# A change to a kernel

A Trainium2 kernel in Tile. Each change is traced through the code before it is run; then its result is given, and at the end why.

## The inputs

From the reference program:

~~~python
kernel_name = 'mk_seq_postln_d1_jaxref_r4_feef26'
_drawn_inputs = setup_inputs
def setup_inputs(seed: int=0):
    np.random.seed(seed)
    _w = jnp.asarray
    def _L0_attn_setup():
        import jax, jax.numpy as jnp
        import numpy as np
        B, N, C = (8, 1024, 256)
        key = jax.random.key(seed)
        k1, k2, k3 = jax.random.split(key, 3)
        x = jax.random.normal(k1, (B, N, C), dtype=jnp.float32)
        w_qkv = jax.random.normal(k2, (3 * C, C), dtype=jnp.float32) * C ** (-0.5)
        w_conv1 = jax.random.normal(k3, (C,), dtype=jnp.float32) * C ** (-0.5)
        return {'x': x, 'w_qkv': w_qkv, 'w_conv1': w_conv1}
    _L0_attn_in = _L0_attn_setup()
    def _L0_ffn_setup():
        import jax, jax.numpy as jnp
        import numpy as np
        D = 256
        H = 192
        E = 8
        K = 2
        NS = 2
        ROUTE_SCALE = 1.0
        def _gated_mlp(x, w1, w2):
            h = x @ w1.T
            y, g = jnp.split(h, 2, axis=-1)
            return y * jax.nn.silu(g) @ w2.T
        key = jax.random.key(seed)
        ks = jax.random.split(key, 6)
        s = 0.02
        return {'x': jax.random.normal(ks[0], (2, 256, D), jnp.float32), 'gate_w': jax.random.normal(ks[1], (E, D), jnp.float32) * s, 'W1': jax.random.normal(ks[2], (E, 2 * H, D), jnp.float32) * s, 'W2': jax.random.normal(ks[3], (E, D, H), jnp.float32) * s, 'Ws1': jax.random.normal(ks[4], (2 * NS * H, D), jnp.float32) * s, 'Ws2': jax.random.normal(ks[5], (D, NS * H), jnp.float32) * s}
    _L0_ffn_in = _L0_ffn_setup()
    _d = {'L0_attn_x': _L0_attn_in['x'], 'L0_attn_w_qkv': _L0_attn_in['w_qkv'], 'L0_attn_w_conv1': _L0_attn_in['w_conv1'], 'L0_ffn_gate_w': _L0_ffn_in['gate_w'], 'L0_ffn_W1': _L0_ffn_in['W1'], 'L0_ffn_W2': _L0_ffn_in['W2'], 'L0_ffn_Ws1': _L0_ffn_in['Ws1'], 'L0_ffn_Ws2': _L0_ffn_in['Ws2']}
    _x0 = _d['L0_attn_x']
    _d['L0_attn_x'] = jax.random.normal(jax.random.fold_in(jax.random.key(seed), 1), (2, 2048, 256), dtype=_x0.dtype)
    del _x0
    return _d
def setup_inputs(seed=0):
    import zlib
    import numpy as np
    out = dict(_drawn_inputs(seed))
    spreads = {}
    factors = {'L0_ffn_gate_w': 8.0,
     'L0_ffn_W1': 8.0,
     'L0_ffn_W2': 8.0,
     'L0_ffn_Ws1': 2.875,
     'L0_ffn_Ws2': 2.794}
    for name, (base, spread) in spreads.items():
        noise = np.random.default_rng([zlib.crc32(name.encode()), seed]).standard_normal(out[name].shape)
        drawn = base * np.exp(spread * noise) if base else spread * noise
        out[name] = jnp.asarray(drawn.astype(out[name].dtype))
    for name, factor in factors.items():
        out[name] = (out[name] * factor).astype(out[name].dtype)
    return out
~~~

## The kernel

This version passes the check below. Lines that stand in the diff are not repeated here, as marked.

~~~python
from contextlib import ExitStack
import concourse.bass as bass
import concourse.tile as tile
from concourse import mybir
from concourse.bass import IndirectOffsetOnAxis, ds
from concourse._compat import with_exitstack
F32 = mybir.dt.float32
F32R = mybir.dt.float32r
F16 = mybir.dt.float16
I32 = mybir.dt.int32
AF = mybir.ActivationFunctionType
ALU = mybir.AluOpType
AX = mybir.AxisListType
PSUM = bass.MemoryType.PSUM
DRAM = bass.MemoryType.DRAM
P = 128
D = 256
E = 8
H = 192
HS = 384
NBATCH = 2
TPB = 16
NT = NBATCH * TPB
T = NT * P
# ... lines 25 to 66 stand in the diff
    G.affine_select(out=ident, in_=onesf, pattern=[[-1, P]], compare_op=ALU.is_equal,
                    fill=0.0, base=0, channel_multiplier=1)
    ones16 = cst.tile([P, P], F16, name="ones16")
    G.memset(ones16, 1.0)
# ... lines 71 to 192 stand in the diff
        V.tensor_scalar(y.bitcast(I32), v.bitcast(I32), 1, None, ALU.logical_shift_right)
        V.tensor_scalar(y.bitcast(I32), y.bitcast(I32), -1, 0x5F3759DF, ALU.mult, ALU.add)
        for _ in range(3):
# ... lines 196 to 399 stand in the diff
    def l1(b):
        if b % 4 == 0:
            _, vs = nc.values_load_multi_w_load_instructions(
                bexp[0:1, b:b + 4], engines=[mybir.EngineType.PE], min_val=0, max_val=E - 1,
                skip_runtime_bounds_check_because="counted on chip over the 8 experts")
            for j in range(4):
# ... lines 406 to 431 stand in the diff
        st["A", b] = (A, Lo, wb)
    def l2(b):
        A, Lo, wb = st.pop(("A", b))
# ... lines 435 to 453 stand in the diff
            ta(b - 1)
        if 0 <= b + 2 < NBLK:
# ... lines 456 to 496 stand in the diff
    from concourse.bass_utils import run_bass_kernel_spmd
    g = {k: np.asarray(v) for k, v in inputs.items()}
    wqkv = g["L0_attn_w_qkv"]
    arrays = {
        "x": g["L0_attn_x"].reshape(T, D),
        "wq": wqkv[0:D],
        "wkT": wqkv[D:2 * D].T,
        "wv": wqkv[2 * D:3 * D],
        "wvT": wqkv[2 * D:3 * D].T,
        "wc": g["L0_attn_w_conv1"],
        "gwT": g["L0_ffn_gate_w"].T,
        "w1T": g["L0_ffn_W1"].transpose(0, 2, 1),
        "w2T": g["L0_ffn_W2"].transpose(0, 2, 1),
        "ws1T": g["L0_ffn_Ws1"].T,
        "ws2T": g["L0_ffn_Ws2"].T,
    }
    arrays = {k: np.ascontiguousarray(v) for k, v in arrays.items()}
    nc = bacc.Bacc("TRN2", target_bir_lowering=False, num_devices=1)
    args = [nc.dram_tensor(k, v.shape, mybir.dt.from_np(v.dtype), kind="ExternalInput").ap()
            for k, v in arrays.items()]
    res = nc.dram_tensor("res", (T, D), F32, kind="ExternalOutput").ap()
    with tile.TileContext(nc) as tc:
        moe_block(tc, *args, res)
    r = run_bass_kernel_spmd(nc, [arrays], core_ids=[0])
    return r.results[0]["res"].reshape(NBATCH, TPB * P, D)
~~~

## The check

Each version is built for the chip and then run in the instruction-level simulator with its race detector on. The run must end, and the outputs must be finite and agree with the reference within bounds. A version can fail by a data race, a semaphore race, a deadlock, NaN or inf, wrong values, a read of memory that it has not written, or a refusal by the build. The simulator fills memory that was never written with NaN and refuses most reads of bytes that still belong to an earlier tile. Tile gives a tile its slot at its first write; tiles of one tag take their slots in the order in which the code first writes them, while other ready work may be reordered; a deadlock over slots is found when the kernel is built.

## Change 1, to the kernel above

~~~diff
--- before.py
+++ after.py
@@ -25,42 +25,54 @@
 NBLK = (2 * T + E * (P - 1)) // P
 NBC = 72
 XW = D + E
-PRE = 5
-MAGIC = 12582912.0
+RND = 12582912.0
+G4 = 4
+GN = 8
+PRE = 10
+MID = (12, 36)
+NACC = 2
 @with_exitstack
 def moe_block(ctx, tc, x, wq, wkT, wv, wvT, wc, gwT, w1T, w2T, ws1T, ws2T, out):
     nc = tc.nc
     V, S, G, TE, SY = nc.vector, nc.scalar, nc.gpsimd, nc.tensor, nc.sync
     cst = ctx.enter_context(tc.tile_pool(name="cst", bufs=1))
     wts = ctx.enter_context(tc.tile_pool(name="wts", bufs=1))
-    rows = ctx.enter_context(tc.tile_pool(name="rows", bufs=33))
-    xTp = ctx.enter_context(tc.tile_pool(name="xTp", bufs=6))
-    small = ctx.enter_context(tc.tile_pool(name="small", bufs=4))
+    rows = ctx.enter_context(tc.tile_pool(name="rows", bufs=1))
+    small = ctx.enter_context(tc.tile_pool(name="small", bufs=2))
     dram = ctx.enter_context(tc.tile_pool(name="dram", bufs=1, space=DRAM))
     ps = ctx.enter_context(tc.tile_pool(name="ps", bufs=2, space=PSUM))
-    def psum(shape, tag, bufs):
-        return ps.tile(shape, F32, tag=tag, name=tag, bufs=bufs)
+    shp = ctx.enter_context(tc.tile_pool(name="shp", bufs=1))
+    def psum(shape, tag):
+        return ps.tile(shape, F32, tag=tag, name=tag, bufs={"t": 2, "h": 3, "y": 2, "i": 1}[tag])
     x1d = dram.tile([T + P, XW], F32, name="x1d")
-    ysd = dram.tile([NBLK * P, D], F32, name="ysd")
-    xr = [rows.tile([P, XW], F32, tag="row", name=f"x{i}") for i in range(NT)]
+    accd = [dram.tile([T + P, D], F32, name=f"acc{k}") for k in range(NACC)]
+    rt_ctx = ExitStack()
+    rt = rt_ctx.enter_context(tc.tile_pool(name="rt", bufs=1))
     pre_ctx = ExitStack()
     pre = pre_ctx.enter_context(tc.tile_pool(name="pre", bufs=1))
-    def load_w(src, name):
-        t = pre.tile([P, 2, D], F32, name=name)
-        SY.dma_start(out=t, in_=src.rearrange("(c p) d -> p c d", p=P))
+    xr = [rows.tile([P, XW], F32, name=f"x{i}") for i in range(NT)]
+    W1 = wts.tile([P, E, 2, 2, 2 * H], F32R, name="W1")
+    W2 = wts.tile([P, E, 4, D], F32R, name="W2")
+    Ws1 = wts.tile([P, 2, 2, 2 * HS], F32R, name="Ws1")
+    Ws2 = wts.tile([P, 3, 2, D], F32R, name="Ws2")
+    def load_x(i):
+        SY.dma_start(out=xr[i][:, 0:D], in_=x[i * P:(i + 1) * P, :])
+    def load_w(src, name, n=D):
+        t = pre.tile([P, 2, n], F32, name=name)
+        SY.dma_start(out=t[:, :, 0:D], in_=src.rearrange("(c p) d -> p c d", p=P))
         return t
     wq_s = load_w(wq, "wq_s")
     wc_s = pre.tile([P, 2], F32, name="wc_s")
     SY.dma_start(out=wc_s, in_=wc.rearrange("(c p) -> p c", p=P))
     for i in range(TPB):
-        (SY if i % 2 else S).dma_start(out=xr[i][:, 0:D], in_=x[i * P:(i + 1) * P, :])
+        load_x(i)
     wkT_s = load_w(wkT, "wkT_s")
     wv_s = load_w(wv, "wv_s")
-    wvT_s = load_w(wvT, "wvT_s")
-    for i in range(TPB, NT):
-        (SY if i % 2 else S).dma_start(out=xr[i][:, 0:D], in_=x[i * P:(i + 1) * P, :])
+    wvT_s = load_w(wvT, "wvT_s", XW)
     gw_s = cst.tile([P, 2, E], F32, name="gw_s")
     SY.dma_start(out=gw_s, in_=gwT.rearrange("(c p) e -> p c e", p=P))
+    for i in range(TPB, NT):
+        load_x(i)
     onesf = cst.tile([P, P], F32, name="onesf")
     G.memset(onesf, 1.0)
     ident = cst.tile([P, P], F32, name="ident")
@@ -71,122 +83,166 @@
     tri16 = cst.tile([P, P], F16, name="tri16")
     G.affine_select(out=tri16, in_=ones16, pattern=[[1, P]], compare_op=ALU.is_gt,
                     fill=0.0, base=0, channel_multiplier=-1)
+    kw = dict(channel_multiplier=0, allow_small_or_imprecise_dtypes=True)
     iop = cst.tile([P, P], F16, name="iop")
-    G.iota(iop, pattern=[[1, P]], base=0, channel_multiplier=0, allow_small_or_imprecise_dtypes=True)
+    G.iota(iop, pattern=[[1, P]], base=0, **kw)
     iob = cst.tile([P, NBC], F32, name="iob")
-    G.iota(iob, pattern=[[1, NBC]], base=0, channel_multiplier=0, allow_small_or_imprecise_dtypes=True)
+    G.iota(iob, pattern=[[1, NBC]], base=0, **kw)
     iob16 = cst.tile([P, NBC], F16, name="iob16")
-    G.iota(iob16, pattern=[[1, NBC]], base=0, channel_multiplier=0, allow_small_or_imprecise_dtypes=True)
+    G.iota(iob16, pattern=[[1, NBC]], base=0, **kw)
     ioe = cst.tile([P, E], F32, name="ioe")
-    G.iota(ioe, pattern=[[-1, E]], base=E, channel_multiplier=0, allow_small_or_imprecise_dtypes=True)
-    tid = cst.tile([P, TPB], F32, name="tid")
-    G.iota(tid, pattern=[[P, TPB]], base=1, channel_multiplier=1, allow_small_or_imprecise_dtypes=True)
+    G.iota(ioe, pattern=[[1, E]], base=0, **kw)
+    ior = cst.tile([P, E], F32, name="ior")
+    G.iota(ior, pattern=[[-1, E]], base=E, **kw)
+    kw["channel_multiplier"] = 1
+    tid16 = rt.tile([P, TPB, NBC], F16, name="tid16")
+    G.iota(tid16, pattern=[[P, TPB], [0, NBC]], base=1, **kw)
     padc = cst.tile([P, 1], F32, name="padc")
-    G.iota(padc, pattern=[[0, 1]], base=T + 1, channel_multiplier=1, allow_small_or_imprecise_dtypes=True)
-    zrow = rows.tile([P, XW], F32, tag="row", name="zrow")
+    G.iota(padc, pattern=[[0, 1]], base=T + 1, **kw)
+    azs = [pre.tile([P, TPB, 32], F32, name=f"azs{k}") for k in range(2)]
+    for t in azs:
+        G.memset(t, 0.0)
+    gwp = cst.tile([P, 2, 32], F32, name="gwp")
+    G.memset(gwp, 0.0)
+    G.tensor_copy(gwp[:, :, 0:E], gw_s)
+    zrow = pre.tile([P, XW], F32, name="zrow")
     G.memset(zrow, 0.0)
-    SY.dma_start(out=x1d[T:T + P, :], in_=zrow)
-    W1 = wts.tile([P, E, 2, 2, 2 * H], F32R, name="W1")
-    W2 = wts.tile([P, E, 4, D], F32R, name="W2")
-    Ws1 = wts.tile([P, 2, 2, 2 * HS], F32R, name="Ws1")
-    Ws2 = wts.tile([P, 3, 2, D], F32R, name="Ws2")
     stg_ctx = ExitStack()
     stg = stg_ctx.enter_context(tc.tile_pool(name="stg", bufs=2))
     def split(dst_hi, dst_lo, raw):
         S.copy(dst_hi, raw)
         G.tensor_tensor(dst_lo, raw, dst_hi.bitcast(F32), ALU.subtract)
-    for c in range(2):
-        r = stg.tile([P, 2 * HS], F32, tag="stg", name="r1")
-        SY.dma_start(out=r, in_=ws1T[c * P:(c + 1) * P, :])
-        split(Ws1[:, c, 0, :], Ws1[:, c, 1, :], r)
-    r = stg.tile([P, 3, D], F32, tag="stg", name="r2")
-    SY.dma_start(out=r, in_=ws2T.rearrange("(c p) d -> p c d", p=P))
-    split(Ws2[:, :, 0, :], Ws2[:, :, 1, :], r)
-    for e in range(E):
-        r = stg.tile([P, 2, 2 * H], F32, tag="stg", name="r3")
-        SY.dma_start(out=r, in_=w1T[e].rearrange("(c p) h -> p c h", p=P))
-        split(W1[:, e, :, 0, :], W1[:, e, :, 1, :], r)
-    for e in range(E):
+    def wload_shared():
+        for c in range(2):
+            for h in range(2):
+                o = slice(h * HS, (h + 1) * HS)
+                r = stg.tile([P, HS], F32, tag="stg", name="r1")
+                SY.dma_start(out=r, in_=ws1T[c * P:(c + 1) * P, o])
+                split(Ws1[:, c, 0, o], Ws1[:, c, 1, o], r)
+        for c in range(3):
+            r = stg.tile([P, D], F32, tag="stg", name="r2")
+            SY.dma_start(out=r, in_=ws2T[c * P:(c + 1) * P, :])
+            split(Ws2[:, c, 0, :], Ws2[:, c, 1, :], r)
+    def wload(e):
+        for c in range(2):
+            r = stg.tile([P, 2 * H], F32, tag="stg", name="r3")
+            SY.dma_start(out=r, in_=w1T[e, c * P:(c + 1) * P, :])
+            split(W1[:, e, c, 0, :], W1[:, e, c, 1, :], r)
         r = stg.tile([P, 2, D], F32, tag="stg", name="r4")
         SY.dma_start(out=r[:, 0, :], in_=w2T[e, 0:P, :])
         SY.dma_start(out=r[0:64, 1, :], in_=w2T[e, P:H, :])
         SY.dma_start(out=r[64:P, 1, :], in_=w2T[e, P:H, :])
         split(W2[:, e, 0:4:2, :], W2[:, e, 1:4:2, :], r)
-    acol = pre.tile([P, NT], F32, name="acol")
-    tok = pre.tile([P, NT], F32, name="tok")
-    avb = [pre.tile([P, D], F32, name=f"avb{b}") for b in range(NBATCH)]
+    tok = cst.tile([P, NT], F32, name="tok")
+    nmean = cst.tile([P, NT], F32, name="nmean")
+    rstd = cst.tile([P, NT], F32, name="rstd")
+    avb = [cst.tile([P, XW], F32, name=f"avb{b}") for b in range(NBATCH)]
+    xg = cst.tile([P, NT, E], F32, name="xg")
+    sgb = cst.tile([P, E], F32, name="sgb")
     def bcast_rows(col, wmat, dst):
-        pt = psum([P, D], "y", 2)
+        n = dst.shape[1]
+        pt = psum([P, n], "y")
         for c in range(2):
             TE.matmul(pt, col[:, c:c + 1].to_broadcast([P, P]), wmat[:, c, :], start=c == 0, stop=c == 1)
         S.copy(dst, pt)
     ub = pre.tile([P, D], F32, name="ub")
     bcast_rows(wc_s, wq_s, ub)
+    def gate_folds():
+        for c in range(2):
+            pt = psum([P, E], "y")
+            for k in range(2):
+                TE.matmul(pt, wv_s[:, k, c * P:(c + 1) * P], gw_s[:, k, :], start=k == 0, stop=k == 1)
+            V.tensor_copy(wvT_s[:, c, D:XW], pt)
+        pt = psum([P, E], "y")
+        for k in range(2):
+            TE.matmul(pt, onesf, gw_s[:, k, :], start=k == 0, stop=k == 1)
+        V.tensor_copy(sgb, pt)
     def dot(i, vec, dst):
-        junk = pre.tile([P, D], F32, tag="junk", name="junk", bufs=2)
+        junk = pre.tile([P, D], F32, tag="junk", name="junk", bufs=1)
         V.scalar_tensor_tensor(junk, xr[i][:, 0:D], 1.0, vec, ALU.mult, ALU.mult, accum_out=dst)
-    def wsum(b, col, dst, scale):
-        pt = [psum([P, 1], "h", 2) for _ in range(2)]
+    def wsum(b, az, dst, scale):
+        pt = psum([P, D], "h")
+        for r in range(TPB // G4):
+            for j in range(G4):
+                k = r * G4 + j
+                TE.matmul(pt[32 * j:32 * j + 32, :], az[:, k, :], xr[b * TPB + k][:, 0:D],
+                          start=r == 0, stop=r == TPB // G4 - 1, tile_position=(0, 32 * j))
+        sp = pre.tile([P, D], F32, tag="wsp", name="wsp")
+        S.copy(sp, pt)
+        pc = psum([P, 2], "y")
+        for c in range(2):
+            TE.matmul(pc[:, c:c + 1], sp[:, c * P:(c + 1) * P], onesf[:, 0:1], start=True, stop=True)
+        V.tensor_scalar(dst, pc, scale, None, ALU.mult)
+    def attention(b):
+        az = azs[0]
         for k in range(TPB):
-            i = b * TPB + k
-            for c in range(2):
-                TE.matmul(pt[c], xr[i][:, c * P:(c + 1) * P], col[:, k:k + 1], start=k == 0, stop=k == TPB - 1)
-        for c in range(2):
-            V.tensor_scalar(dst[:, c:c + 1], pt[c], scale, None, ALU.mult)
-    def attention(b):
-        a = acol[:, b * TPB:(b + 1) * TPB]
-        for k in range(TPB):
-            dot(b * TPB + k, ub, a[:, k:k + 1])
-        s = pre.tile([P, 2], F32, name=f"s{b}")
-        wsum(b, a, s, 1.0 / 16.0)
-        kq = psum([1, D], "y", 2)
+            dot(b * TPB + k, ub, az[:, k, 0:1])
+        a = az[:, :, 0]
+        tk = tok[:, b * TPB:(b + 1) * TPB]
+        V.tensor_tensor(tk, a, a, ALU.subtract)
+        s = small.tile([P, 2], F32, tag="s", name="s")
+        wsum(b, az, s, 1.0 / 16.0)
+        kq = psum([1, D], "y")
         for c in range(2):
             TE.matmul(kq, s[:, c:c + 1], wkT_s[:, c, :], start=c == 0, stop=c == 1)
         m = small.tile([1, 1], F32, tag="m", name="m")
-        V.reduce_max(m, kq, axis=AX.X)
-        V.tensor_scalar(m, m, -1.0, None, ALU.mult)
+        V.reduce_max(m, kq, axis=AX.X, negate=True)
         pr = pre.tile([1, D], F32, tag="pr", name="pr")
         sm = small.tile([1, 1], F32, tag="sm", name="sm")
         S.activation(pr, kq, AF.Exp, bias=m, scale=1.0, accum_out=sm)
         V.reciprocal(sm, sm)
-        pc_p = psum([P, 2], "y", 2)
+        pc_p = psum([P, 2], "y")
         for c in range(2):
             TE.matmul(pc_p[:, c:c + 1], pr[:, c * P:(c + 1) * P], sm, start=True, stop=True)
         pc = small.tile([P, 2], F32, tag="pc", name="pc")
         V.tensor_copy(pc, pc_p)
         rb = pre.tile([P, D], F32, tag="rb", name="rb")
         bcast_rows(pc, wv_s, rb)
-        bc = pre.tile([P, TPB], F32, tag="bc", name="bc")
+        bc = small.tile([P, TPB], F32, tag="bc", name="bc")
         for k in range(TPB):
             dot(b * TPB + k, rb, bc[:, k:k + 1])
         mx = small.tile([P, 1], F32, tag="mx", name="mx")
         V.reduce_max(mx, bc, axis=AX.X)
-        mt = psum([1, P], "y", 2)
+        mt = psum([1, P], "y")
         TE.transpose(mt, mx, ident)
         m1 = small.tile([1, 1], F32, tag="m", name="m1")
-        V.reduce_max(m1, mt, axis=AX.X)
-        mb = psum([P, 1], "y", 2)
+        V.reduce_max(m1, mt, axis=AX.X, negate=True)
+        mb = psum([P, 1], "y")
         TE.matmul(mb, onesf[0:1, :], m1, start=True, stop=True)
         nm = small.tile([P, 1], F32, tag="nm", name="nm")
-        V.tensor_scalar(nm, mb, -1.0, None, ALU.mult)
-        pe = pre.tile([P, TPB], F32, tag="pe", name="pe")
+        V.tensor_copy(nm, mb)
         ss = small.tile([P, 1], F32, tag="ss", name="ss")
-        S.activation(pe, bc, AF.Exp, bias=nm, scale=1.0, accum_out=ss)
-        tb = psum([P, 1], "y", 2)
+        S.activation(azs[1][:, :, 0], bc, AF.Exp, bias=nm, scale=1.0, accum_out=ss)
+        S.activation(tk, tk, AF.Exp)
+        tb = psum([P, 1], "y")
         TE.matmul(tb, onesf, ss, start=True, stop=True)
         ri = small.tile([P, 1], F32, tag="ri", name="ri")
         V.reciprocal(ri, tb)
         tv = small.tile([P, 2], F32, tag="tv", name="tv")
-        wsum(b, pe, tv, ri)
+        wsum(b, azs[1], tv, ri)
         bcast_rows(tv, wvT_s, avb[b])
-        tk = tok[:, b * TPB:(b + 1) * TPB]
-        V.tensor_tensor(tk, a, a, ALU.subtract)
-        S.activation(tk, tk, AF.Exp)
         te = small.tile([P, TPB], F32, tag="te", name="te")
         V.reciprocal(te, tk)
         V.tensor_tensor(tk, tk, te, ALU.mult)
-    def rsqrt(v, n):
-        y = small.tile([P, n], F32, tag="rs_y", name="rs_y")
+    def gate_x(g):
+        xT = pre.tile([P, 2, G4, P], F32, tag="xT", name="xT", bufs=1)
+        for h in range(2):
+            pt = psum([P, 2, 2, P], "t")
+            for k in range(2):
+                for c in range(2):
+                    TE.transpose(pt[:, c, k, :], xr[g * G4 + 2 * h + k][:, c * P:(c + 1) * P], ident)
+            S.copy(xT[:, :, 2 * h:2 * h + 2, :], pt)
+        pt = psum([P, P], "h")
+        for c in range(2):
+            for j in range(G4):
+                TE.matmul(pt[32 * j:32 * j + 32, :], gwp[:, c, :], xT[:, c, j, :], start=c == 0, stop=c == 1,
+                          tile_position=(0, 32 * j))
+        lt = pre.tile([P, P], F32, tag="lt", name="lt", bufs=2)
+        S.copy(lt, pt)
+        pl = psum([P, G4, 32], "t")
+        TE.transpose(pl.rearrange("p a b -> p (a b)"), lt, ident)
+        V.tensor_copy(xg[:, g * G4:(g + 1) * G4, :], pl[:, :, 0:E])
+    def rsqrt_to(y, v, n):
         q = small.tile([P, n], F32, tag="rs_q", name="rs_q")
         h = small.tile([P, n], F32, tag="rs_h", name="rs_h")
         V.tensor_scalar(h, v, -0.5, None, ALU.mult)
@@ -196,204 +252,230 @@
             V.tensor_tensor(q, y, y, ALU.mult)
             V.tensor_tensor(q, q, h, ALU.mult)
             V.scalar_tensor_tensor(y, q, 1.5, y, ALU.add, ALU.mult)
-        return y
-    GN = 4
-    def normalize(tiles, sums, dsts):
+    def stats(tiles, sums, nm, rs):
         n = len(tiles)
-        nmean = small.tile([P, n], F32, tag="nmean", name="nmean")
-        V.tensor_scalar(nmean, sums, -1.0 / D, None, ALU.mult)
+        V.tensor_scalar(nm, sums, -1.0 / D, None, ALU.mult)
         sq = small.tile([P, n], F32, tag="sq", name="sq")
         for j in range(n):
-            jk = small.tile([P, D], F32, tag="jk", name="jk", bufs=2)
-            S.activation(jk, tiles[j], AF.Square, bias=nmean[:, j:j + 1], scale=1.0, accum_out=sq[:, j:j + 1])
+            jk = small.tile([P, D], F32, tag="jk", name="jk")
+            S.activation(jk, tiles[j], AF.Square, bias=nm[:, j:j + 1], scale=1.0, accum_out=sq[:, j:j + 1])
         v = small.tile([P, n], F32, tag="var", name="var")
         V.tensor_scalar(v, sq, 1.0 / D, 1e-5, ALU.mult, ALU.add)
-        y = rsqrt(v, n)
-        for j in range(n):
-            V.tensor_scalar(dsts[j], tiles[j], nmean[:, j:j + 1], y[:, j:j + 1], ALU.add, ALU.mult)
+        rsqrt_to(rs, v, n)
     def ln1(i0):
         sums = small.tile([P, GN], F32, tag="sums", name="sums")
         tl = [xr[i0 + j][:, 0:D] for j in range(GN)]
         for j in range(GN):
             i = i0 + j
-            V.scalar_tensor_tensor(tl[j], avb[i // TPB], tok[:, i:i + 1], tl[j], ALU.mult, ALU.add,
+            V.scalar_tensor_tensor(tl[j], avb[i // TPB][:, 0:D], tok[:, i:i + 1], tl[j], ALU.mult, ALU.add,
                                    accum_out=sums[:, j:j + 1])
-        normalize(tl, sums, tl)
-    xT = [None] * (NT // 2)
-    xTd = {}
-    lg = psum([P, NT, E], "lg", 1)
-    def gate(j):
-        pt = psum([P, 2, 2, P], "t", 2)
+        nm, rs = nmean[:, i0:i0 + GN], rstd[:, i0:i0 + GN]
+        stats(tl, sums, nm, rs)
+        for j in range(GN):
+            G.tensor_scalar(tl[j], tl[j], nm[:, j:j + 1], rs[:, j:j + 1], ALU.add, ALU.mult)
+    NB8 = [P, TPB, E]
+    def t3(t):
+        return t.unsqueeze(2).to_broadcast(NB8)
+    def e3(t):
+        return t.unsqueeze(1).to_broadcast(NB8)
+    oh = [[rt.tile(NB8, F32, name=f"oh{b}{k}") for k in range(2)] for b in range(NBATCH)]
+    cnt = [rt.tile([P, E], F32, name=f"cnt{b}") for b in range(NBATCH)]
+    fdt = [rt.tile([P, 2, TPB], F32, name=f"fd{b}") for b in range(NBATCH)]
+    Pt = {}
+    spt = [rt.tile([P, 2, TPB], F16, name=f"sp{b}") for b in range(NBATCH)]
+    onesv = rt.tile([P, P], F32, name="onesv")
+    G.memset(onesv, 1.0)
+    def tmp(name, shape=None, dt=F32):
+        return rt.tile(shape or NB8, dt, tag=name, name=name)
+    def onehot_p(b, k):
+        Pt[b, k] = rt.tile([P, TPB, P], F16, tag="Pt", name="Pt", bufs=3)
+        V.tensor_tensor(Pt[b, k], iop.unsqueeze(1).to_broadcast([P, TPB, P]),
+                        spt[b][:, k, :].unsqueeze(2).to_broadcast([P, TPB, P]), ALU.is_equal)
+    def route(b):
+        sl = slice(b * TPB, (b + 1) * TPB)
+        L = xg[:, sl, :]
+        t1 = tmp("t1")
+        V.tensor_tensor(t1, t3(tok[:, sl]), e3(avb[b][:, D:XW]), ALU.mult)
+        V.tensor_tensor(L, L, t1, ALU.add)
+        V.tensor_tensor(t1, t3(nmean[:, sl]), e3(sgb), ALU.mult)
+        V.tensor_tensor(L, L, t1, ALU.add)
+        V.tensor_tensor(L, L, t3(rstd[:, sl]), ALU.mult)
+        L2 = tmp("L2")
+        m1 = tmp("m1", [P, TPB])
+        mk = tmp("mk", [P, TPB])
+        kx = tmp("kx", [P, TPB])
+        for k in range(2):
+            src, m = (L, m1) if k == 0 else (L2, mk)
+            V.reduce_max(m, src, axis=AX.X)
+            V.tensor_tensor(t1, src, t3(m), ALU.is_equal)
+            V.tensor_tensor(t1, t1, e3(ior), ALU.mult)
+            V.reduce_max(kx, t1, axis=AX.X)
+            V.tensor_tensor(oh[b][k], t1, t3(kx), ALU.is_equal)
+            if k == 0:
+                V.scalar_tensor_tensor(L2, oh[b][0], -3.0e38, L, ALU.mult, ALU.add)
+        M = tmp("M")
+        V.tensor_tensor(M, oh[b][0], oh[b][1], ALU.add)
+        M16 = tmp("M16", [P, E, TPB], F16)
+        V.tensor_copy(M16.rearrange("p e t -> p t e"), M)
+        Mf = M16.rearrange("p e t -> p (e t)")
+        tr = psum([P, 2, E, TPB], "h")
+        TE.matmul(tr[:, 0].rearrange("p e t -> p (e t)"), ones16, Mf, start=True, stop=True)
+        TE.matmul(tr[:, 1].rearrange("p e t -> p (e t)"), tri16, Mf, start=True, stop=True)
+        C = tmp("C", [P, E, TPB])
+        V.tensor_tensor_scan(C.rearrange("p e t -> p (e t)"), onesv, tr[:, 0].rearrange("p e t -> p (e t)"),
+                             0.0, ALU.mult, ALU.add)
+        cp = tmp("cp", [P, E])
+        V.memset(cp[:, 0:1], 0.0)
+        V.tensor_copy(cp[:, 1:E], C[:, 0:E - 1, TPB - 1])
+        V.tensor_tensor(cnt[b], C[:, :, TPB - 1], cp, ALU.subtract)
+        if b:
+            V.tensor_tensor(cp, cp, cnt[0], ALU.subtract)
+        V.tensor_tensor(C, C, tr[:, 0], ALU.subtract)
+        V.tensor_tensor(C, C, tr[:, 1], ALU.add)
+        V.tensor_tensor(C, C, cp.unsqueeze(2).to_broadcast([P, E, TPB]), ALU.subtract)
+        pos = tmp("pos", [P, 2, TPB])
+        for k in range(2):
+            V.tensor_tensor(t1, oh[b][k], C.rearrange("p e t -> p t e"), ALU.mult)
+            V.reduce_sum(pos[:, k, :], t1, axis=AX.X)
+        fd = fdt[b]
+        V.tensor_scalar(fd, pos, 1.0 / P, -127.0 / 256.0, ALU.mult, ALU.add)
+        V.tensor_scalar(fd, fd, RND, -RND, ALU.add, ALU.add)
+        V.scalar_tensor_tensor(spt[b], fd, -float(P), pos, ALU.mult, ALU.add)
+        if b == 0:
+            for k in range(2):
+                onehot_p(b, k)
+        V.tensor_tensor(t1, L, t3(m1), ALU.subtract)
+        S.activation(t1, t1, AF.Exp)
+        V.reduce_sum(kx, t1, axis=AX.X)
+        V.reciprocal(kx, kx)
+        V.tensor_tensor(M, M, t3(kx), ALU.mult)
+        for i in range(TPB):
+            r = xr[b * TPB + i]
+            G.tensor_tensor(r[:, D:XW], t1[:, i, :], M[:, i, :], ALU.mult)
+            SY.dma_start(out=x1d[(b * TPB + i) * P:(b * TPB + i + 1) * P, :], in_=r)
+    be = cst.tile([P, NBC], F32, name="be")
+    bexp = cst.tile([P, NBC], I32, name="bexp")
+    idx = cst.tile([P, NBC], I32, name="idx")
+    def blocks():
+        nb = tmp("nb", [P, E])
+        V.tensor_tensor(nb, cnt[0], cnt[1], ALU.add)
+        V.tensor_scalar(nb, nb, 1.0 / P, 127.0 / 128.0 - 127.0 / 256.0, ALU.mult, ALU.add)
+        V.tensor_scalar(nb, nb, RND, -RND, ALU.add, ALU.add)
+        bs = tmp("bs", [P, E])
+        V.tensor_tensor_scan(bs, onesv[:, 0:E], nb, 0.0, ALU.mult, ALU.add)
+        V.tensor_tensor(bs, bs, nb, ALU.subtract)
+        ix = psum([P, 2, NBC], "i")
+        for b in range(NBATCH):
+            n = 0
+            for k in range(2):
+                if b:
+                    onehot_p(b, k)
+                t1 = tmp("t1")
+                kx = tmp("kx", [P, TPB])
+                V.tensor_tensor(t1, oh[b][k], e3(bs), ALU.mult)
+                V.reduce_sum(kx, t1, axis=AX.X)
+                sd = tmp("sd", [P, TPB], F16)
+                V.tensor_tensor(sd, kx, fdt[b][:, k, :], ALU.add)
+                Bt = rt.tile([P, TPB, NBC], F16, tag="Bt", name="Bt", bufs=2)
+                V.tensor_tensor(Bt, iob16.unsqueeze(1).to_broadcast([P, TPB, NBC]),
+                                sd.unsqueeze(2).to_broadcast([P, TPB, NBC]), ALU.is_equal)
+                V.tensor_tensor(Bt, Bt, tid16, ALU.mult)
+                for i in range(TPB):
+                    TE.matmul(ix[:, b, :], Pt[b, k][:, i, :], Bt[:, i, :], start=n == 0, stop=n == 2 * TPB - 1)
+                    n += 1
+        i1 = tmp("i1", [P, NBC])
+        i2 = tmp("i2", [P, NBC])
+        V.tensor_scalar(i1, ix[:, 1, :], 0.0, float(T // 2), ALU.is_gt, ALU.mult)
+        V.tensor_tensor(i1, i1, ix[:, 0, :], ALU.add)
+        V.tensor_tensor(i1, i1, ix[:, 1, :], ALU.add)
+        V.tensor_scalar(i2, i1, 0.0, padc, ALU.is_equal, ALU.mult)
+        V.scalar_tensor_tensor(idx, i2, -1.0, i1, ALU.add, ALU.add)
+        ge = rt.tile([P, NBC, E], F32, tag="Bt", name="ge", bufs=2)
+        V.tensor_tensor(ge, iob.unsqueeze(2).to_broadcast([P, NBC, E]),
+                        bs.unsqueeze(1).to_broadcast([P, NBC, E]), ALU.is_ge)
+        V.reduce_sum(be, ge, axis=AX.X)
+        V.tensor_scalar(be, be, -1.0, None, ALU.add)
+        V.tensor_copy(bexp, be)
+    gate_folds()
+    attention(0)
+    for g in range(TPB // G4):
+        gate_x(g)
+    wload_shared()
+    attention(1)
+    for g in range(TPB // G4, NT // G4):
+        gate_x(g)
+    SY.dma_start(out=x1d[T:T + P, :], in_=zrow)
+    for k in range(NACC):
+        for i in range(0, NT + 1, 3):
+            SY.dma_start(out=accd[k][i * P:(i + 3) * P, :].rearrange("(a p) d -> p a d", p=P),
+                         in_=zrow[:, 0:D].unsqueeze(1).to_broadcast([P, 3, D]))
+    for e in range(E):
+        wload(e)
+    for b in range(NBATCH):
+        for g in range(TPB // GN):
+            ln1(b * TPB + g * GN)
+        route(b)
+    stg_ctx.close()
+    pre_ctx.close()
+    blocks()
+    def shared(j):
+        pt = psum([P, 2, 2, P], "t")
         for k in range(2):
             for c in range(2):
                 TE.transpose(pt[:, c, k, :], xr[2 * j + k][:, c * P:(c + 1) * P], ident)
-        xT[j] = xTp.tile([P, 2, 2, P], F32, tag="xT", name=f"xT{j}")
-        S.copy(xT[j], pt)
-        if j >= PRE:
-            xTd[j] = dram.tile([P, 4 * P], F32, name=f"xTd{j}")
-            SY.dma_start(out=xTd[j], in_=xT[j].rearrange("p c k t -> p (c k t)"))
-        for k in range(2):
-            for c in range(2):
-                TE.matmul(lg[:, 2 * j + k, :], xT[j][:, c, k, :], gw_s[:, c, :], start=c == 0, stop=c == 1)
-    for b in range(NBATCH):
-        attention(b)
-        for g in range(TPB // GN):
-            ln1(b * TPB + g * GN)
-            for j in range(GN // 2):
-                gate((b * TPB + g * GN) // 2 + j)
-    stg_ctx.close()
-    pre_ctx.close()
-    work = ctx.enter_context(tc.tile_pool(name="work", bufs=2))
-    rt_ctx = ExitStack()
-    rt = rt_ctx.enter_context(tc.tile_pool(name="rt", bufs=1))
-    oi_sl = cst.tile([P, 2, NT], I32, name="slots")
-    ohb = cst.tile([P, NBC, E], F32, name="ohb")
-    bexp = cst.tile([P, NBC], I32, name="bexp")
-    idx = cst.tile([P, NBC], I32, name="idx")
-    def big(name):
-        return rt.tile([P, NT, E], F32, name=name)
-    def bc3(t):
-        return t.unsqueeze(2).to_broadcast([P, NT, E])
-    L = big("L")
-    V.tensor_copy(L, lg)
-    ebc = ioe.unsqueeze(1).to_broadcast([P, NT, E])
-    t1 = big("t1")
-    L2 = big("L2")
-    oh = [big("oh0"), big("oh1")]
-    mxs = [rt.tile([P, NT], F32, name=f"mx{k}") for k in range(2)]
-    kx = rt.tile([P, NT], F32, name="kx")
-    for k in range(2):
-        src = L if k == 0 else L2
-        V.reduce_max(mxs[k], src, axis=AX.X)
-        V.tensor_tensor(t1, src, bc3(mxs[k]), ALU.is_equal)
-        V.tensor_tensor(t1, t1, ebc, ALU.mult)
-        V.reduce_max(kx, t1, axis=AX.X)
-        V.tensor_tensor(oh[k], t1, bc3(kx), ALU.is_equal)
-        if k == 0:
-            V.scalar_tensor_tensor(L2, oh[0], -3.0e38, L, ALU.mult, ALU.add)
-    M16 = rt.tile([P, NT, E], F16, name="M16")
-    V.tensor_tensor(M16, oh[0], oh[1], ALU.add)
-    Mv = M16.rearrange("p t e -> p e t")
-    rk = psum([P, E, NT], "h", 2)
-    tt = psum([P, E, NT], "h", 2)
-    TE.matmul(tt, ones16, Mv, start=True, stop=True)
-    TE.matmul(rk, tri16, Mv, start=True, stop=True)
-    Cs = rt.tile([P, E, NT], F32, name="Cs")
-    onesv = rt.tile([P, E * NT], F32, name="onesv")
-    G.memset(onesv, 1.0)
-    V.tensor_tensor_scan(Cs.rearrange("p e t -> p (e t)"), onesv, tt.rearrange("p e t -> p (e t)"), 0.0, ALU.mult, ALU.add)
-    cp = rt.tile([P, E], F32, name="cp")
-    V.memset(cp, 0.0)
-    V.tensor_copy(cp[:, 1:E], Cs[:, 0:E - 1, NT - 1])
-    nb = rt.tile([P, E], F32, name="nb")
-    V.tensor_tensor(nb, Cs[:, :, NT - 1], cp, ALU.subtract)
-    V.tensor_scalar(nb, nb, 1.0 / P, 127.0 / 128.0 - 127.0 / 256.0, ALU.mult, ALU.add)
-    V.tensor_scalar(nb, nb, MAGIC, -MAGIC, ALU.add, ALU.add)
-    bs = rt.tile([P, E], F32, name="bs")
-    V.tensor_tensor_scan(bs, onesv[:, 0:E], nb, 0.0, ALU.mult, ALU.add)
-    V.tensor_tensor(bs, bs, nb, ALU.subtract)
-    of = rt.tile([P, E], F32, name="of")
-    V.scalar_tensor_tensor(of, bs, float(P), cp, ALU.mult, ALU.subtract)
-    V.tensor_tensor(Cs, Cs, tt, ALU.subtract)
-    V.tensor_tensor(Cs, Cs, rk, ALU.add)
-    V.tensor_tensor(Cs, Cs, of.unsqueeze(2).to_broadcast([P, E, NT]), ALU.add)
-    sl = rt.tile([P, 2, NT], F32, name="sl")
-    for k in range(2):
-        V.tensor_tensor(t1, oh[k], Cs.rearrange("p e t -> p t e"), ALU.mult)
-        V.reduce_sum(sl[:, k, :], t1, axis=AX.X)
-    V.tensor_copy(oi_sl, sl)
-    sd = rt.tile([P, 2, NT], F32, name="sd")
-    V.tensor_scalar(sd, sl, 1.0 / P, -127.0 / 256.0, ALU.mult, ALU.add)
-    V.tensor_scalar(sd, sd, MAGIC, -MAGIC, ALU.add, ALU.add)
-    sp = rt.tile([P, 2, NT], F32, name="sp")
-    V.scalar_tensor_tensor(sp, sd, -float(P), sl, ALU.mult, ALU.add)
-    ix = [psum([P, NBC], "y", 2) for _ in range(2)]
-    for hf in range(2):
-        for n, (k, j) in enumerate((k, j) for j in range(TPB) for k in range(2)):
-            i = hf * TPB + j
-            po = rt.tile([P, P], F16, tag="po", name="po", bufs=4)
-            V.tensor_scalar(po, iop, sp[:, k, i:i + 1], None, ALU.is_equal)
-            bo = rt.tile([P, NBC], F16, tag="bo", name="bo", bufs=4)
-            V.tensor_scalar(bo, iob16, sd[:, k, i:i + 1], tid[:, j:j + 1], ALU.is_equal, ALU.mult)
-            TE.matmul(ix[hf], po, bo, start=n == 0, stop=n == 2 * TPB - 1)
-    i1 = rt.tile([P, NBC], F32, name="i1")
-    i2 = rt.tile([P, NBC], F32, name="i2")
-    V.tensor_scalar(i1, ix[1], 0.0, float(T // 2), ALU.is_gt, ALU.mult)
-    V.tensor_tensor(i1, i1, ix[0], ALU.add)
-    V.tensor_tensor(i1, i1, ix[1], ALU.add)
-    V.tensor_scalar(i2, i1, 0.0, padc, ALU.is_equal, ALU.mult)
-    V.scalar_tensor_tensor(idx, i2, -1.0, i1, ALU.add, ALU.add)
-    ge = rt.tile([P, NBC, E], F32, name="ge")
-    V.tensor_tensor(ge, iob.unsqueeze(2).to_broadcast([P, NBC, E]), bs.unsqueeze(1).to_broadcast([P, NBC, E]), ALU.is_ge)
-    be = rt.tile([P, NBC], F32, name="be")
-    V.reduce_sum(be, ge, axis=AX.X)
-    V.tensor_scalar(bexp, be, -1.0, None, ALU.add)
-    V.tensor_copy(ohb[:, :, E - 1], ge[:, :, E - 1])
-    V.tensor_tensor(ohb[:, :, 0:E - 1], ge[:, :, 0:E - 1], ge[:, :, 1:E], ALU.subtract)
-    V.tensor_tensor(t1, L, bc3(mxs[0]), ALU.subtract)
-    S.activation(t1, t1, AF.Exp)
-    V.reduce_sum(kx, t1, axis=AX.X)
-    V.reciprocal(kx, kx)
-    V.tensor_tensor(t1, t1, bc3(kx), ALU.mult)
-    V.tensor_tensor(L2, oh[0], oh[1], ALU.add)
-    for i in range(NT):
-        G.tensor_tensor(xr[i][:, D:XW], t1[:, i, :], L2[:, i, :], ALU.mult)
-        SY.dma_start(out=x1d[i * P:(i + 1) * P, :], in_=xr[i])
-    rt_ctx.close()
-    def shared(j, zf):
-        if j >= PRE:
-            xT[j] = xTp.tile([P, 2, 2, P], F32, tag="xT", name=f"xR{j}")
-            SY.dma_start(out=xT[j].rearrange("p c k t -> p (c k t)"), in_=xTd[j])
-        src = xT[j].rearrange("p c k t -> p c (k t)")
-        hi = work.tile([P, 2, 2 * P], F32R, tag="shx", name="shx", bufs=1)
-        lo = work.tile([P, 2, 2 * P], F32R, tag="slx", name="slx", bufs=1)
-        S.copy(hi, src)
-        V.tensor_tensor(lo, src, hi.bitcast(F32), ALU.subtract)
-        ah = work.tile([P, 3, 2 * P], F32R, tag="ah", name="ah", bufs=1)
-        al = work.tile([P, 3, 2 * P], F32R, tag="al", name="al", bufs=1)
+        pf = pt.rearrange("p c k t -> p c (k t)")
+        hi = shp.tile([P, 2, 2 * P], F32R, tag="shx", name="shx")
+        lo = shp.tile([P, 2, 2 * P], F32R, tag="slx", name="slx")
+        S.copy(hi, pf)
+        V.tensor_tensor(lo, pf, hi.bitcast(F32), ALU.subtract)
+        ah = shp.tile([P, 3, 2 * P], F32R, tag="ah", name="ah")
+        al = shp.tile([P, 3, 2 * P], F32R, tag="al", name="al")
         for q in range(3):
-            pt = psum([P, 2, 2 * P], "h", 2)
-            for s in range(2):
+            ph = psum([P, 2, 2 * P], "h")
+            for s in (1, 0):
                 n = 0
                 for c in range(2):
                     for l, w in ((hi, 0), (lo, 0), (hi, 1)):
                         o = s * HS + q * P
-                        TE.matmul(pt[:, s, :], Ws1[:, c, w, o:o + P], l[:, c, :], start=n == 0, stop=n == 5)
+                        TE.matmul(ph[:, s, :], Ws1[:, c, w, o:o + P], l[:, c, :], start=n == 0, stop=n == 5)
                         n += 1
-            sg = work.tile([P, 2 * P], F32, tag="ssg", name="ssg")
-            S.activation(sg, pt[:, 1, :], AF.Silu)
-            ac = work.tile([P, 2 * P], F32, tag="sac", name="sac")
-            V.tensor_tensor(ac, pt[:, 0, :], sg, ALU.mult)
+            sg = shp.tile([P, 2 * P], F32, tag="ssg", name="ssg", bufs=2)
+            S.activation(sg, ph[:, 1, :], AF.Silu)
+            ac = shp.tile([P, 2 * P], F32, tag="sac", name="sac", bufs=2)
+            V.tensor_tensor(ac, ph[:, 0, :], sg, ALU.mult)
             S.copy(ah[:, q, :], ac)
-            V.tensor_tensor(al[:, q, :], ac, ah[:, q, :].bitcast(F32), ALU.subtract)
+            (G if j < PRE else V).tensor_tensor(al[:, q, :], ac, ah[:, q, :].bitcast(F32), ALU.subtract)
         for k in range(2):
-            z = psum([P, D], "y", 2)
+            z = psum([P, D], "y")
             n = 0
             for q in range(3):
                 for l, w in ((ah, 0), (al, 0), (ah, 1)):
                     TE.matmul(z, l[:, q, k * P:(k + 1) * P], Ws2[:, q, w, :], start=n == 0, stop=n == 8)
                     n += 1
-            zf(2 * j + k, z)
-    def add_x(i, z):
-        V.tensor_tensor(xr[i][:, 0:D], z, xr[i][:, 0:D], ALU.add)
+            xi = xr[2 * j + k][:, 0:D]
+            V.tensor_tensor(xi, z, xi, ALU.add)
+    nxt = 0
     for j in range(PRE):
-        shared(j, add_x)
+        shared(j)
+    rt_ctx.close()
+    rp = ctx.enter_context(tc.tile_pool(name="rp", bufs=2))
+    nxt = PRE
     st = {}
     def gather(b):
-        xg = rows.tile([P, XW], F32, tag="row", name="xg")
-        G.indirect_dma_start(out=xg, out_offset=None, in_=x1d,
+        xgt = rp.tile([P, XW], F32, tag="xg", name="xg", bufs=5)
+        G.indirect_dma_start(out=xgt, out_offset=None, in_=x1d,
                              in_offset=IndirectOffsetOnAxis(ap=idx[:, b:b + 1], axis=0))
-        st["xg", b] = xg
+        st["xg", b] = xgt
     def tx(b):
-        xg = st.pop(("xg", b))
+        xgt = st.pop(("xg", b))
         wj = small.tile([P, E], F32, tag="wj", name="wj")
         wb = small.tile([P, 1], F32, tag="wb", name="wb", bufs=8)
-        V.scalar_tensor_tensor(wj, xg[:, D:XW], 1.0, ohb[:, b, :], ALU.mult, ALU.mult, accum_out=wb)
-        pt = psum([P, 2, P], "t", 2)
-        for c in range(2):
-            TE.transpose(pt[:, c, :], xg[:, c * P:(c + 1) * P], ident)
-        hi = work.tile([P, 2, P], F32R, tag="xhi", name="xhi", bufs=3)
-        lo = work.tile([P, 2, P], F32R, tag="xlo", name="xlo", bufs=3)
+        V.scalar_tensor_tensor(wj, ioe, be[:, b:b + 1], xgt[:, D:XW], ALU.is_equal, ALU.mult, accum_out=wb)
+        pt = psum([P, 2, P], "t")
+        for c in range(2):
+            TE.transpose(pt[:, c, :], xgt[:, c * P:(c + 1) * P], ident)
+        hi = rp.tile([P, 2, P], F32R, tag="xhi", name="xhi", bufs=3)
+        lo = rp.tile([P, 2, P], F32R, tag="xlo", name="xlo", bufs=3)
         S.copy(hi, pt)
         V.tensor_tensor(lo, pt, hi.bitcast(F32), ALU.subtract)
         st["x", b] = (hi, lo, wb)
@@ -406,26 +488,26 @@
                 st["e", b + j] = vs[j]
         e = st["e", b]
         hi, lo, wb = st.pop(("x", b))
-        pt = psum([P, 2 * H], "h", 2)
+        pt = psum([P, 2 * H], "h")
         n = 0
         for c in range(2):
             for l, w in ((hi, 0), (lo, 0), (hi, 1)):
                 TE.matmul(pt, l[:, c, :], W1[:, ds(e, 1), c, w, :].rearrange("p a h -> p (a h)"),
                           start=n == 0, stop=n == 5)
                 n += 1
-        sg = work.tile([P, H], F32, tag="rsg", name="rsg")
+        sg = rp.tile([P, H], F32, tag="rsg", name="rsg")
         S.activation(sg, pt[:, H:2 * H], AF.Silu)
-        ac = work.tile([P, 2 * P], F32, tag="rac", name="rac")
+        ac = rp.tile([P, 2 * P], F32, tag="rac", name="rac")
         V.tensor_tensor(ac[:, 0:H], pt[:, 0:H], sg, ALU.mult)
         V.tensor_copy(ac[:, H:2 * P], ac[:, P:H])
         st["a", b] = (ac, wb)
     def ta(b):
         ac, wb = st.pop(("a", b))
-        pt = psum([P, 2, P], "t", 2)
+        pt = psum([P, 2, P], "t")
         TE.transpose(pt[:, 0, :], ac[:, 0:P], ident)
         TE.transpose(pt[:, 1, :], ac[:, P:2 * P], ident)
-        A = work.tile([P, 2, P], F32R, tag="A", name="A")
-        Lo = work.tile([P, P], F32R, tag="Lo", name="Lo")
+        A = rp.tile([P, 2, P], F32R, tag="A", name="A")
+        Lo = rp.tile([P, P], F32R, tag="Lo", name="Lo")
         S.copy(A, pt)
         V.tensor_tensor(Lo, pt[:, 0, :], A[:, 0, :].bitcast(F32), ALU.subtract)
         V.tensor_tensor(A[64:P, 1, :], pt[64:P, 1, :], A[64:P, 1, :].bitcast(F32), ALU.subtract)
@@ -435,19 +517,23 @@
         e = st.pop(("e", b))
         def w(q, p1=P):
             return W2[0:p1, ds(e, 1), q, :].rearrange("p a d -> p (a d)")
-        y = psum([P, D], "y", 2)
+        y = psum([P, D], "y")
         TE.matmul(y, A[:, 0, :], w(0), start=True, stop=False)
         TE.matmul(y, Lo, w(0), start=False, stop=False)
         TE.matmul(y, A[:, 0, :], w(1), start=False, stop=False)
         TE.matmul(y, A[:, 1, :], w(2), start=False, stop=False)
         TE.matmul(y, A[0:64, 1, :], w(3, 64), start=False, stop=True)
-        ys = work.tile([P, D], F32, tag="ys", name="ys", bufs=3)
+        ys = rp.tile([P, D], F32, tag="ys", name="ys", bufs=4)
         S.activation(ys, y, AF.Copy, scale=wb)
-        SY.dma_start(out=ysd[b * P:(b + 1) * P, :], in_=ys)
-    for s in range(NBLK + 8):
+        st["y", b] = ys
+    def scatter(b):
+        ys = st.pop(("y", b))
+        G.indirect_dma_start(out=accd[b % NACC], out_offset=IndirectOffsetOnAxis(ap=idx[:, b:b + 1], axis=0),
+                             in_=ys, in_offset=None, compute_op=ALU.add)
+    for s in range(NBLK + 9):
         if s < NBLK:
             gather(s)
-        b = s - 5
+        b = s - 4
         if 0 <= b < NBLK:
             l1(b)
         if 0 <= b - 1 < NBLK:
@@ -456,41 +542,33 @@
             tx(b + 2)
         if 0 <= b - 2 < NBLK:
             l2(b - 2)
-    acc = {}
-    for i in range(NT):
-        if i < 2 * PRE:
-            acc[i] = xr[i]
-        else:
-            acc[i] = rows.tile([P, XW], F32, tag="row", name=f"acc{i}")
-    GB = 8
-    def combine(g):
-        for i in range(g * GB, (g + 1) * GB):
-            if i >= 2 * PRE:
-                SY.dma_start(out=acc[i][:, 0:D], in_=x1d[i * P:(i + 1) * P, 0:D])
-        for k in range(2):
-            for i in range(g * GB, (g + 1) * GB):
-                G.indirect_dma_start(out=acc[i][:, 0:D], out_offset=None, in_=ysd,
-                                     in_offset=IndirectOffsetOnAxis(ap=oi_sl[:, k, i:i + 1], axis=0),
-                                     compute_op=ALU.add)
-    def finish(tiles, sums):
-        tl = [acc[i][:, 0:D] for i in tiles]
-        normalize(tl, sums, tl)
-        for i, o in zip(tiles, tl):
-            SY.dma_start(out=out[i * P:(i + 1) * P, :], in_=o)
-    for g in range(NT // GB):
-        combine(g)
-    for j in range(PRE):
-        sums = small.tile([P, 2], F32, tag="sums", name="sums2")
-        for k in range(2):
-            V.reduce_sum(sums[:, k:k + 1], acc[2 * j + k][:, 0:D], axis=AX.X)
-        finish([2 * j, 2 * j + 1], sums)
-    for j in range(PRE, NT // 2):
-        sums = small.tile([P, 2], F32, tag="sums", name="sums3")
-        def zf(i, z, sums=sums):
-            V.scalar_tensor_tensor(acc[i][:, 0:D], z, 1.0, acc[i][:, 0:D], ALU.mult, ALU.add,
-                                   accum_out=sums[:, i % 2:i % 2 + 1])
-        shared(j, zf)
-        finish([2 * j, 2 * j + 1], sums)
+        if 0 <= b - 4 < NBLK:
+            scatter(b - 4)
+        if s in MID:
+            shared(nxt)
+            nxt += 1
+    while nxt < NT // 2:
+        shared(nxt)
+        nxt += 1
+    GL = 4
+    for g in range(NT // GL):
+        tl = [xr[g * GL + j][:, 0:D] for j in range(GL)]
+        ab = []
+        for k in range(NACC):
+            t = rp.tile([P, GL, D], F32, tag=f"ld{k}", name=f"ld{k}")
+            SY.dma_start(out=t, in_=accd[k][g * GL * P:(g + 1) * GL * P, :].rearrange("(a p) d -> p a d", p=P))
+            ab.append(t)
+        sums = small.tile([P, GL], F32, tag="sums", name="sums2")
+        for j in range(GL):
+            V.tensor_tensor(tl[j], tl[j], ab[0][:, j, :], ALU.add)
+            V.scalar_tensor_tensor(tl[j], tl[j], 1.0, ab[1][:, j, :], ALU.mult, ALU.add, accum_out=sums[:, j:j + 1])
+        nm = small.tile([P, GL], F32, tag="nm2", name="nm2")
+        rs = small.tile([P, GL], F32, tag="rs2", name="rs2")
+        stats(tl, sums, nm, rs)
+        for j in range(GL):
+            i = g * GL + j
+            G.tensor_scalar(tl[j], tl[j], nm[:, j:j + 1], rs[:, j:j + 1], ALU.add, ALU.mult)
+            SY.dma_start(out=out[i * P:(i + 1) * P, :], in_=tl[j])
 def kernel(**inputs):
     import numpy as np
     import concourse.bacc as bacc
~~~

### Trace

1. Hunks in order.
   - Constants and pools: `PRE` 10, `MID`, `NACC`, `MAGIC` becomes `RND`; `rows` holds 32 fixed tiles; new `shp`, `rt` opened earlier; PSUM tags t2, h3, y2, i1; `accd[2]` replaces `ysd`.
   - Loads: `load_x`; `wvT_s` widened to 264 columns.
   - Constants: `ior`, `tid16`, `azs`, `gwp`, `zrow`.
   - Weight staging in functions, tag "stg".
   - Attention: `wsum` uses column tiles; `gate_folds` and `gate_x` give logits from raw x.
   - `stats`/`ln1`: the apply step moves to GpSimd.
   - `route(b)`, `blocks()`: routing per batch, index matmuls into tag "i".
   - `shared`: transposes afresh from `xr`.
   - Block loop: lag 4, scatter-add into `accd`, two `shared` calls inside.
   - Tail: two loads per group, add, normalize, store.

2. SBUF total in bytes, tiles rounded to 32. `cst`: 7072. `wts`: 49152+32768+12288+6144 = 100352. `rows`: 32×1056 = 33792. `small`: (17×32+2×64+1024)×2 + 8×32 = 3648. `shp`: 2048+2048+3072+3072+2048+2048 = 14336. `rt`: 5312 for `tid16`, `oh`, `cnt`, `fd`, `sp`, `onesv`; 2656 for the route temporaries; `Pt` 12288; `Bt` 4608; the rest 672; in all 25536. `pre`: weights 8288, wc included in it, plus `azs` 4096, `zrow` 1056, five 1 KiB tiles 5120, `xT` 4096, `lt` 1024, making 23680. `stg`: 2×2048 = 4096. The sum is 212512. The Trainium skill's SBUF page leaves about 208 KiB on trn2. It fits by about 300 bytes. `rp` later is 38560, against the 53312 that `rt`, `pre` and `stg` gave back.

3. PSUM: 2+3+2+1 = 8 banks. Largest tiles: `[P,2,2,P]` and `[P,2,2*P]` fp32, 2048 bytes each; `[P,264]` is 1056. Each stays in one bank.

4. `wsum`: does accumulation survive four interleaved groups in one bank? Round r=0 starts `pt[32*j:32*j+32, :]` for j=0..3, each another 32-partition quadrant; r=3 stops. The PSUM page makes the cleared region bank × written quadrants, so no start touches another quadrant. The stationary `az[:, k, :]` has 32 columns, so all 32 rows are written. Columns 1 to 31 are zero from `G.memset(t, 0.0)`, column 0 comes from `dot` or the Exp. Summing `sp` against `onesf[:, 0:1]` adds rows 0, 32, 64, 96 and zeros: the former result.

5. `gate_x`: for c=0 all j start, for c=1 all stop, again one quadrant per j. Row 32j+e, column t transposes to `pl[t, j, e]`, which goes to `xg[:, g*4+j, e]`. `gwp` columns 8 to 31 are zeroed, so `lt` is fully written. Both `gate_x` loops are traced before `ln1` overwrites `xr`; Tile orders that write after the transposes.

6. Are the folded logits the same? LN output·gw = rstd·(x·gw + tok·(av·gw) + nmean·Σgw). `gate_folds` makes (wv^T gw) by channel in `wvT_s[:, c, D:XW]`, with `gate_folds()` called before `attention(0)`; `bcast_rows` then delivers av·gw in `avb[:, D:XW]`. `sgb` is `onesf` × gw. The terms match; `nmean` already carries the minus sign.

7. `negate=True` appears twice on `reduce_max`. The first replaces max followed by ×-1. The second gives -max in `m1`, the broadcast matmul keeps it, `V.tensor_copy(nm, mb)` stores it. Signs agree. Whether the builder takes that keyword is not visible here.

8. Routing numbers. The scan `C` runs over (e, t), 128 columns, equal to `onesv`. For b=1, `cp` loses `cnt[0]`, so position = local prefix + batch-0 count. `fd` = round(pos/128 − 127/256) = floor; `spt` lies in 0..127, exact in F16. `sd` = bs+fd ≤ 71, exact. `tid16` reaches 128·15+127+1 = 2048, still exact in F16. Batch 1 adds 2048 where positive; zero takes `padc`, so `idx` = T+p. `NBLK` = 9208//128 = 71 covers the worst split.

9. `ix` holds two groups in one bank. Batch 0's 32 matmuls end at n=31; then batch 1's start clears bits, not data. Group 0 never adds again, and columns are disjoint. The reads of `ix` come after both.

10. Slots in `rt`: `Pt` has three. `route(0)` fills two; `blocks` b=1,k=0 takes the third; k=1 waits for the matmuls on `Pt[0,0]`, written earlier in the code and needing nothing later. `t1` has one slot: `route(1)` waits for GpSimd's reads in `route(0)`, whose only inputs are earlier. `ge` shares "Bt", 2304 bytes in either dtype. No cycle.

11. Scatter-add: do repeated rows lose additions? Within one block all tokens belong to one expert, so each token occurs once; pads are T+p, distinct by partition. Block b and b+2 write the same `accd` tile and can name one token under two experts. The DMA page warns that accumulates on the same bytes must wait for each other's semaphore. Both are Tile-tracked writes of one DRAM tile, and Tile generates that wait; blocks of opposite parity use separate tensors. Zeroing covers i=0,3,…,30, three tiles each: 33 = (T+P)/128, so pad rows too. Accumulate is issued from GpSimd, as required.

12. Block loop: s runs 0..79. `gather(0)` at s=0, `tx(0)` at s=2, `l1(0)` s=4, `l2(0)` s=6, `scatter(0)` s=8. A middle trip, s=40: gather 40, l1 36, tx 38, l2 34, scatter 32. Block 70 scatters at s=78. Live tiles: xg three of 5, ys three of 4, wb under 8. At b=68 the expert load covers columns 68..71, inside 72.

13. Weight choice: `ioe` is now 0..7 and `be` is count−1, so `is_equal` picks expert e; `ior` keeps the descending tie-break. Unused blocks read zero rows from `x1d[T:T+P]`.

14. `shared`: j 0..9 before the loop, 10 and 11 at s=12 and 36, 12..15 after. All 16 pairs run once. `xi` is read by the x1d store and the transposes before the add; Tile keeps that order. GpSimd gets only SBUF operands (`ac`, `ah`, `xr`, `rstd`). VectorE operations have at most one PSUM tensor input: `pf` with `hi`, `C` with `tr`.

15. The tail reads each `accd` tile after the last scatters, by tracked dependence, adds both, and normalizes with full sums from `accum_out`. All rows are stored.

16. Weighing: nothing followed reaches a failure. The riskiest access is the scatter-add into shared rows, closed by `accd[b % NACC]` being a tracked tile with unique `idx` per block; the about 300 spare bytes and `negate=True` are the remaining doubts. The forecast is that the version passes.

Verdict before the run: it passes the check (chance of passing: 74 in 100).

### Result

The version passed the check.

## Why change 1 passed

A near version read memory that it had not written, or went out of bounds:

~~~text
RuntimeError: Attempt to read data for sbuf tensor wvT_s_144 (id: 46) accessed memory that's partially uninitialized
~~~

From that version to this one:

~~~diff
--- before.py
+++ after.py
@@ -397,6 +397,6 @@
         V.tensor_scalar(be, be, -1.0, None, ALU.add)
         V.tensor_copy(bexp, be)
+    gate_folds()
     attention(0)
-    gate_folds()
     for g in range(TPB // G4):
         gate_x(g)
~~~

The easiest place to break was `wvT_s`. It is allocated with `load_w(wvT, "wvT_s", XW)`, 264 columns in each of two halves, but the DMA fills only `t[:, :, 0:D]`, 256 of them. The other 8 are written solely by `V.tensor_copy(wvT_s[:, c, D:XW], pt)` inside `gate_folds`. Near its end `attention(0)` calls `bcast_rows(tv, wvT_s, avb[b])`; its matmul takes `wmat[:, c, :]`, all 264.

The passing version calls `gate_folds()` before `attention(0)`, so every column has a writer earlier in the code. The near version differs only in that call's place. Tile derives dependences from code order, so there the matmul counts as coming before the write, and no wait could supply the columns. The message names `wvT_s_144` as "partially uninitialized": 256 of 264 columns written fits that exactly, though the message does not name the reading instruction; the matmul is the likely reader.

The rule is the check's: a plain matmul's read of bytes never written fails. It comes from the message and the simulator. On a chip the near order would put stale SBUF into `avb[0][:, D:XW]`, and from there into the logits through `route`; not run there.

The trace in hindsight. Step 6 decided it: it gives the one writer of `wvT_s[:, c, D:XW]`, the call order, and the reader through `bcast_rows`. Step 16 ranked the scatter-add as riskiest instead and left this read out. The space total of 212512 bytes, with about 300 spare, recounts. The result settles the doubts over the build's acceptance of `negate=True` and the tight fit. In the simulator it also supports step 11's claim that the tracked `accd` writes are ordered; the wait itself is not printed, so that rested on what Tile does.

To carry over. When a tile is widened and its load still fills only the old columns, find the writer of the added columns and check that it is called before the first full-width read.
